# A change to a kernel

A Trainium2 kernel in raw Bass. Each change is traced through the code before it is run; then its result is given, and at the end why.

## The inputs

The reference program's inputs, by name, type and shape:

~~~text
L0_attn_x: float32 [8, 1024, 256]
L0_attn_W_in: float32 [768, 256]
L0_attn_W_out: float32 [256, 256]
L0_ffn_routing_W: float32 [8, 256]
L0_ffn_expert_bias: float32 [8]
L0_ffn_sW1: float32 [256, 128]
L0_ffn_sb1: float32 [128]
L0_ffn_sW2: float32 [128, 256]
L0_ffn_sb2: float32 [256]
L0_ffn_rW1: float32 [8, 256, 128]
L0_ffn_rb1: float32 [8, 128]
L0_ffn_rW2: float32 [8, 128, 256]
L0_ffn_rb2: float32 [8, 256]
L0_c: float32 [8, 256]
L0_wmod: float32 [256, 1536]
~~~

## The kernel

This version passes the check below. Parts that the changes do not touch are left out, as marked.

~~~python
import concourse.bass as bass
from concourse import mybir
from contextlib import ExitStack
import numpy as np
B, S, D = 8, 1024, 256
P = 128
KD = D // P
H, DH = 16, 16
E = 8
NE = E + 1
HID = 4 * D // E
CT = 512
NT = CT // P
CB = S // CT
# ... lines 15 to 19 left out
QS = 32
SPL = 2 * (3 * E + 1)
LQ = 2 * QS
# ... lines 23 to 66 left out
def build(nc, x_d, w_in_d, w_out_d, rout_d, ebias_d, sw1_d, sb1_d, sw2_d, sb2_d,
          rw1_d, rb1_d, rw2_d, rb2_d, c_d, wmod_d, const_d, out_d):
    f32, f32r, bf16 = mybir.dt.float32, mybir.dt.float32r, mybir.dt.bfloat16
    ALU = mybir.AluOpType
    ACT = mybir.ActivationFunctionType
    AX = mybir.AxisListType
    EPS_LN, EPS_DEN = 1e-5, 1e-7
    ctx = ExitStack()
    with ctx:
        def sb(name, shape, dt=f32):
            return ctx.enter_context(nc.sbuf_tensor(name, shape, dt))
        def sem(name):
            return ctx.enter_context(nc.semaphore(name))
        const = sb("const", [P, sum(CONSTS.values()) - CONSTS["cfsel"]])
        cv, at = {}, 0
        for k, n in CONSTS.items():
            if k != "cfsel":
                cv[k] = const[:, at:at + n]
                at += n
        ident = cv["ident"]
        before = cv["before"].unsqueeze(1).to_broadcast([P, NT, E * E])
        after = cv["after"].unsqueeze(1).to_broadcast([P, NT, E * E])
        PC = ("-half", "half", "one", "eps", "1/D") + tuple(range(15, 0, -2))
        pool_c = sb("pool_c", [P, len(PC)])
        cfsel = sb("cfsel", [SPL // 2, E, P], bf16)
        winH = sb("winH", [P, KD, 3 * D], f32r)
# ... lines 93 to 101 stand in the diff
        mods = sb("mods", [P, 4, KD, B])
        gates = sb("gates", [P, 2, D])
        gate_rows = nc.dram_tensor("gate_rows", [B, 2 * D], f32).ap()
        bqkv = sb("bqkv", [P, 6, B])
        b1 = sb("b1", [P, B, NE])
        b1row = sb("b1row", [P, NE])
        blog = sb("blog", [LQ, B])
        xin = sb("xin", [P, XS, NT, D])
        x1 = sb("x1", [P, 2, NT, D])
        ntok = sb("ntok", [P, NT, D])
        stats = sb("stats", [P, 2, NT, 6])
        ms = sb("ms", [P, 2, 12, NT])
        n1H = sb("n1H", [P, KD, CT], f32r)
        n1L = sb("n1L", [P, KD, CT], f32r)
        n2H = sb("n2H", [P, 2, KD, CT], f32r)
        n2L = sb("n2L", [P, 2, KD, CT], f32r)
        NF = 18
        feat = sb("feat", [P, NF, KD, CT])
        K0, K1, Q0, Q1, V0, KS, KT3, KA, KT5, QSQ, QT3, QA, QT5, W = range(14)
        attn = feat[:, W + 1]
        gated = feat[:, W + 3].rearrange("p h (t d) -> p h t d", t=2)
        carry = sb("carry", [P, ND, KD])
        zero = sb("zero", [P, 1])
        prod = sb("prod", [P, CT])
        kcarry = sb("kcarry", [P, 1])
        denom = sb("denom", [P, 2, P])
        logT = sb("logT", [P, CT])
        route = sb("route", [P, 10, NT * E])
        L_, NEG, U, MX, RC, Z, Z2, PL, AC, CF = range(10)
        DN, SP = Z, RC
        pair = prod.rearrange("p (g t e j) -> p g t e j", g=2, t=NT, e=E)
        rank = route[:, L_]
        part = sb("part", [P, 2, NT, E], bf16)
        rest = sb("rest", [P, NT, E])
        split = sb("split", [P, NT, P])
        cfR = sb("cfR", [SPL, CT], f32r)
# ... lines 138 to 145 stand in the diff
        def tmp(n):
            v = flat[:, used[0]:used[0] + n]
            used[0] += n
            return v
        win_rows = tmp(6 * D).rearrange("p (m d) -> p m d", m=6)
# ... lines 151 to 157 stand in the diff
        rt_rows = tmp(D)
        gsign, gneg, gabs, gfull = tmp(2 * D), tmp(2 * D), tmp(2 * D), tmp(2 * D)
        assert used[0] <= NF * KD * CT
        late, at_late = hid.rearrange("p g t -> p (g t)"), [0]
        def tmp_late(n):
            v = late[:, at_late[0]:at_late[0] + n]
            at_late[0] += n
            return v
        w1f = [tmp_late(KD * HID).rearrange("p (k h) -> p k h", k=KD)] \
            + [x1[:, e // (E // 2), e % (E // 2)].rearrange("p (k h) -> p k h", k=KD) for e in range(E)]
        w1f_routed = x1.rearrange("p s t (k h) -> p (s t) k h", k=KD)
        cfself = fin.rearrange("p t d -> p (t d)")
        b1_rows, b1T, eb = tmp_late(HID), tmp_late(NE), tmp_late(1)
        rtF = tmp_late(KD * QS).rearrange("p (k e) -> p k e", k=KD)
        r2f, r2h, r2l = tmp_late(D), tmp_late(D), tmp_late(D)
        assert at_late[0] <= NG * CT and NT * D == KD * HID * (E // 2) and E * P == NT * D
        tr = [ctx.enter_context(nc.psum_tensor(f"tr{k}", [P, CT], f32)) for k in range(2)]
        ring = [ctx.enter_context(nc.psum_tensor(f"ring{k}", [P, CT], f32)) for k in range(2)]
        cfb = ctx.enter_context(nc.psum_tensor("cfb", [P, CT], f32))
        misc = ctx.enter_context(nc.psum_tensor("misc", [P, CT], f32))
        acc = [ctx.enter_context(nc.psum_tensor(f"acc{k}", [P, 2, D], f32)) for k in range(2)]
        x_loaded = [sem(f"x_loaded{p}") for p in range(CB)]
        stored = [sem(f"stored{p}") for p in range(CB)]
        stats_ready = [sem(f"stats{n}_ready") for n in range(2)]
# ... lines 182 to 185 left out
        high_ready = [sem(f"high{n}_ready") for n in range(2)]
        low_ready = [sem(f"low{n}_ready") for n in range(2)]
        ring_filled, ring_copied = sem("ring_filled"), sem("ring_copied")
        clipped = sem("clipped")
        squares = sem("squares")
        even_scaled = sem("q_even_scaled")
        odd_ready = sem("odd_ready")
        weighted = sem("values_weighted")
        weighted5 = sem("values_weighted_order_5")
        scanned = sem("prefix_sums")
        carried, kcarried = sem("carried"), sem("head_sums_carried")
        products = sem("order_products")
        added = sem("orders_added")
        numerator = sem("numerator")
        summed = sem("head_sums")
        ksum_ready, prod_ready = sem("key_prefix_sums"), sem("denominator_products")
        den_ready, den_eps, den_inv = sem("denominators"), sem("denominators_eps"), sem("denominators_inverse")
        inv_spread = sem("inverse_spread")
        attn_ready = sem("attention_ready")
        projected = sem("projected")
        gated_ready = sem("gated")
        x1_ready = sem("x1_ready")
        logits_ready, logT_ready, log_tok = sem("logits"), sem("logits_copied"), sem("logits_by_token")
        log_parts = sem("logit_parts")
        exp_ready, inv2_ready = sem("exp_ready"), sem("inverse_of_2_plus_u")
        score_steps, rank_steps = sem("score_steps"), sem("rank_steps")
# ... lines 212 to 218 stand in the diff
        late_products, late_biases, late_weights = (sem(f"late_{n}") for n in ("bias_products", "biases", "weights"))
        b1_row = sem("expert_biases_of_row")
        gate_loaded = [sem("ga_loaded"), sem("gb_loaded")]
        x_v = x_d.rearrange("b (c t p) d -> b c p t d", c=CB, p=P)
        o_v = out_d.rearrange("b (c t p) d -> b c p t d", c=CB, p=P)
        ALL = dict(norm=True, qkv=True, attn=True, second=True, ffn=True)
        def some(*names):
            return {k: k in names for k in ALL}
        FIRST = [(0, 0, some("norm", "qkv", "attn")), (0, 1, some("norm", "qkv", "attn", "second"))]
        LAST = [(B - 1, 0, some("qkv", "attn", "second", "ffn")), (B - 1, 1, some("attn", "second", "ffn")),
# ... lines 229 to 235 stand in the diff
            return i + (p + n) // CB, (p + n) % CB
        def ring_of(i, p, st):
            names = [u for u in RING if st["ffn" if u[0] == "e" else "qkv"]]
            if st["ffn"]:
                n = USES * CB * i + USES * p - 12
                if isinstance(i, int) and i == B:
                    n = USES * (B * CB - 1) - 12 + NE * (p + 1)
                bank = n % 2 if isinstance(i, int) else p % 2
            else:
                n, bank = 6 * (1 + number(i, p)), 0
            return {u: (n + k, (bank + k) % 2) for k, u in enumerate(names)}
        HALVES = ["k0", "k1", "q0", "q1", "v0", "v1"]
        CHUNK0 = {u: (k, k % 2) for k, u in enumerate(HALVES)}
        def ge(eng, s, value):
            if not isinstance(value, int) or value > 0:
                eng.wait_ge(s, value)
        def xin_of(i, p):
            if isinstance(i, int):
                return xin[:, CB * (i % 2) + p]
            return xin[:, bass.ds(CB * (i % 2) + p, 1)].rearrange("p a t d -> p (a t) d")
        def col(t, i):
            return t[:, i:i + 1] if isinstance(i, int) else t[:, bass.ds(i, 1)]
        def gate(which):
            return gates[:, which:which + 1].to_broadcast([P, 2, D])
# ... lines 260 to 264 left out
        def inv_std(pool, n, i, p):
# ... lines 266 to 271 left out
            nc.gpsimd.tensor_tensor(t(1), m0, m1, ALU.subtract).then_inc(mv_steps[n], 1)
# ... lines 273 to 276 left out
            nc.gpsimd.tensor_tensor(t(5), t(2), k_("1/D", NT), ALU.mult).then_inc(mv_steps[n], 1)
# ... lines 278 to 307 left out
        def normalise_second(dve, i, p):
# ... lines 309 to 311 left out
            for t in range(NT):
                last = nc.vector.tensor_scalar(ntok[:, t], x1[:, p, t], ms[:, 1, 3, t:t + 1], ms[:, 1, 9, t:t + 1],
                                               ALU.subtract, ALU.mult)
# ... lines 315 to 318 left out
        in_win, in_wout, in_small, in_const, in_wmod, in_w1, in_w2, in_r2, in_gates = (
            sem(f"in_{n}") for n in ("win", "wout", "small", "const", "wmod", "w1", "w2", "r2", "gate_rows"))
        s_tr = sem("setup_transposed")
        s_silu, s_scT = sem("setup_silu"), sem("setup_scT")
        s_hi, s_mods, s_modps, s_gps, s_g1, s_g2 = (sem(f"setup_{n}") for n in (
# ... lines 324 to 326 left out
        with nc.Block() as block:
            @block.sync
            def _(sp):
# ... lines 330 to 332 left out
                sp.dma_start(b1_rows[1:NE, :], rb1_d).then_inc(in_small, 16)
# ... lines 334 to 336 left out
                    load(sp, 0, p)
                sp.dma_start(wmod, wmod_d.rearrange("(k p) n -> p k n", p=P)).then_inc(in_wmod, 16)
                sp.dma_start(wout_rows, w_out_d.rearrange("(m p) d -> p m d", p=P)).then_inc(in_wout, 16)
                sp.dma_start(w1f[0], sw1_d.rearrange("(k p) h -> p k h", p=P)).then_inc(in_w1, 16)
                sp.dma_start(w1f_routed.rearrange("p e k h -> p (e k) h"),
                             rw1_d.rearrange("e (k p) h -> p (e k) h", p=P)).then_inc(in_w1, 16)
                sp.wait_ge(s_g2, 1)
                sp.dma_start(gate_rows, gfull[0:B, :]).then_inc(in_gates, 16)
                sp.wait_ge(in_gates, 16)
            @block.gpsimd
            def _(pool):
                for n, what in enumerate(PC):
                    value = {"-half": -0.5, "half": 0.5, "one": 1.0, "eps": EPS_LN, "1/D": 1.0 / D}.get(what) or 2.0 / what
                    nc.gpsimd.memset(pool_c[:, n:n + 1], value).then_inc(s_pow, 1)
                nc.gpsimd.memset(split[:, :, :], 1.0).then_inc(s_pow, 1)
                nc.gpsimd.memset(zero[:, :], 0.0).then_inc(s_pow, 1)
                nc.gpsimd.memset(logT[:, :], 0.0).then_inc(s_pow, 1)
                nc.gpsimd.memset(rtF, 0.0).then_inc(s_pow, 1)
                nc.gpsimd.memset(blog[:, :], 0.0).then_inc(s_pow, 1)
                pool.wait_ge(s_pow, len(PC) + 5)
                for p in range(CB):
                    inv_std(pool, 0, 0, p)
            @block.scalar
# ... lines 360 to 370 stand in the diff
                        act.dma_start(r2f[r + copy * E:r + (copy + 1) * E, :], rb2_d).then_inc(in_r2, 16)
                    act.dma_start(r2f[r + 3 * E:r + 3 * E + 1, :],
                                  sb2_d.rearrange("(a d) -> a d", a=1)).then_inc(in_r2, 16)
                act.wait_ge(in_small, 5 * 16)
                nc.scalar.activation(silu_c[0:B, :], c_rows[0:B, :], ACT.Silu).then_inc(s_silu, 1)
                for m in range(6):
                    act.wait_ge(s_tr, 2 + m)
                    for k in range(KD):
                        last = nc.scalar.activation(winT[:, k, m * P:(m + 1) * P], ring[m % 2][:, k * P:(k + 1) * P],
                                                    ACT.Copy, scale=0.25 if m < 4 else 1.0)
                    last.then_inc(s_winT, 1)
                act.wait_ge(s_winT, 6)
                nc.scalar.activation(winH[:, :, :], winT, ACT.Copy).then_inc(s_hi, 1)
                for m in range(2):
                    act.wait_ge(s_tr, 8 + m)
                    for k in range(KD):
                        last = nc.scalar.activation(wo[:, k, m * P:(m + 1) * P], ring[m % 2][:, k * P:(k + 1) * P],
                                                    ACT.Copy)
                    last.then_inc(s_wo, 1)
                normalise_first(act, 0, 0)
# ... lines 391 to 398 stand in the diff
                dve.wait_ge(s_tr, 1)
                nc.vector.tensor_copy(scT, tr[0][:, 0:KD * B].rearrange("p (k b) -> p k b", k=KD)).then_inc(s_scT, 1)
                dve.wait_ge(s_pow, len(PC) + 5)
                nc.vector.tensor_copy(rtF[:, :, 0:E], tr[0][:, 64:64 + KD * E].rearrange("p (k e) -> p k e", k=KD)).then_inc(s_rtT, 1)
                nc.vector.tensor_copy(b1T, tr[0][:, 128:128 + NE]).then_inc(s_b1T, 1)
                dve.wait_ge(s_rtT, 1)
                nc.vector.tensor_copy(rt[:, :, 0], rtF).then_inc(s_rtT, 1)
                dve.wait_ge(s_rtT, 2)
                nc.vector.tensor_tensor(rt[:, :, 1], rtF, rt[:, :, 0].bitcast(f32), ALU.subtract).then_inc(s_rtT, 1)
                token_stats(dve, 0, 0, 0)
                token_stats(dve, 0, 0, 1)
                dve.wait_ge(s_hi, 1)
                nc.vector.tensor_tensor(winL[:, :, :], winT, winH[:, :, :].bitcast(f32), ALU.subtract)
                dve.wait_ge(s_modps, 1)
                mp = misc[:, 0:4 * KD * B].rearrange("p (v k b) -> p v k b", v=4, k=KD)
                for v in range(4):
                    last = nc.vector.tensor_scalar(mods[:, v], mp[:, v], float(v % 2), None, ALU.add)
                last.then_inc(s_mods, 1)
                dve.wait_ge(s_gps, 1)
                g = acc[0][0:B].rearrange("p g d -> p (g d)")
                nc.vector.tensor_scalar(gsign[0:B], g, 0.0, 2.0, ALU.is_ge, ALU.mult).then_inc(s_g1, 1)
                nc.vector.tensor_scalar(gneg[0:B], g, -1.0, 0.25, ALU.mult, ALU.max).then_inc(s_g1, 1)
                dve.wait_ge(s_g1, 2)
                nc.vector.tensor_tensor(gabs[0:B], g, gneg[0:B], ALU.max).then_inc(s_g1, 1)
# ... lines 423 to 430 stand in the diff
            def _(pe):
                pe.wait_ge(in_const, 32)
                pe.wait_ge(in_small, 5 * 16)
                pe.wait_ge(s_silu, 1)
                for k in range(KD):
                    nc.tensor.transpose(tr[0][:, k * B:(k + 1) * B], silu_c[0:B, k * P:(k + 1) * P], ident[0:B, 0:B])
                    nc.tensor.transpose(tr[0][:, 64 + k * E:64 + (k + 1) * E], rt_rows[0:E, k * P:(k + 1) * P],
                                        ident[0:E, 0:E])
                nc.tensor.transpose(tr[0][:, 128:128 + NE], b1_rows[0:NE, :], ident[0:NE, 0:NE]).then_inc(s_tr, 1)
                pe.wait_ge(in_win, 16)
                for m in range(6):
                    if m >= 2:
                        pe.wait_ge(s_winT, m - 1)
                    for k in range(KD):
                        last = nc.tensor.transpose(ring[m % 2][:, k * P:(k + 1) * P], win_rows[:, m, k * P:(k + 1) * P],
                                                   ident)
                    last.then_inc(s_tr, 1)
                pe.wait_ge(in_wout, 16)
                for m in range(2):
                    pe.wait_ge(s_winT, 5 + m)
                    for k in range(KD):
                        last = nc.tensor.transpose(ring[m % 2][:, k * P:(k + 1) * P], wout_rows[:, m, k * P:(k + 1) * P],
                                                   ident)
# ... lines 454 to 456 left out
                for v, col in enumerate((0, 1, 3, 4)):
                    for ch in range(KD):
                        o = (v * KD + ch) * B
                        for k in range(KD):
                            last = nc.tensor.matmul(misc[:, o:o + B], wmod[:, k, col * D + ch * P:col * D + (ch + 1) * P],
                                                    scT[:, k], start=(k == 0), stop=(k == KD - 1))
                last.then_inc(s_modps, 1)
                gcols = wmod.rearrange("p k (s n) -> p k s n", s=2)[:, :, :, 2 * D:3 * D]
                for k in range(KD):
                    last = nc.tensor.matmul(acc[0][0:B], scT[:, k], gcols[:, k], start=(k == 0), stop=(k == KD - 1))
# ... lines 467 to 478 left out
        def _(sp):
# ... lines 480 to 482 left out
            def load_gate(i, which):
                sp.dma_start(gates[:, which], gate_rows[i, which * D:(which + 1) * D].partition_broadcast(P)) \
# ... lines 485 to 511 left out
        def _(pool):
# ... lines 513 to 544 left out
            def split_weights(i, p):
# ... lines 546 to 558 left out
                then(g.tensor_tensor(rest[:, :, :], cf, part[:, 0], ALU.subtract))
                copy(part[:, 1], rest[:, :, :])
                then(g.tensor_tensor(split[:, :, 2 * E:3 * E], rest[:, :, :], part[:, 1], ALU.subtract))
# ... lines 562 to 572 left out
            def step(i, p, st):
# ... lines 574 to 585 left out
                if st["ffn"]:
# ... lines 587 to 595 left out
        def _(act):
            a = nc.scalar
            def highs(n, i, p):
                c = number(i, p)
                for k in range(KD):
                    act.wait_ge(transposed[n], 2 * c + k + 1)
                    out = n1H[:, k] if n == 0 else n2H[:, p, k]
                    a.activation(out, tr[k][:, :], ACT.Copy,
                                 scale=col(mods[:, 2 * n + 1, k], i)).then_inc(high_ready[n], 1)
            def copy_qkv(i, p, use, half):
                at, bank = use[half]
# ... lines 607 to 611 left out
                a.activation(feat[:, (K0 + p, Q0 + p, V0)[m // 2], m % 2], ring[bank][:, :], ACT.Identity,
                             bias=col(bqkv[:, (2, 3, 0, 1, 4, 5)[m]], i)).then_inc(ring_copied, 1)
# ... lines 614 to 617 left out
                    act.wait_ge(clipped, 2 * c + q + 1)
                    if q == 0:
                        ge(act, summed, 2 * c)
                        ge(act, products, ND * c)
                    a.activation(f(s), f(x), ACT.Square).then_inc(squares, 1)
                else:
                    act.wait_ge(squares, 6 * c + 3 * q + 1)
                    a.activation(f((qa, qb)[which - 1]), f(s), ACT.Square,
                                 bias=cv["biases"][:, which - 1:which]).then_inc(squares, 1)
            def scale_even(i, p):
                c = number(i, p)
                act.wait_ge(squares, 6 * c + 6)
                act.wait_ge(odd_ready, 4 * c + 3)
                a.activation(f(QSQ), f(QSQ), ACT.Copy, scale=GAMMA[1], bias=-0.5 * GAMMA[1]).then_inc(even_scaled, 1)
                a.activation(f(QA), f(QA), ACT.Copy, scale=GAMMA[3], bias=-0.125 * GAMMA[3]).then_inc(even_scaled, 1)
            def row_biases(i, use):
                if use:
                    act.wait_ge(ring_copied, use["e8"][0] + 1)
                a.activation(b1row[:, :], b1[:, i] if isinstance(i, int) else b1[:, bass.ds(i, 1)].rearrange("p a e -> p (a e)"),
                             ACT.Copy).then_inc(b1_row, 1)
            def hidden(i, p, use, e):
                at, bank = use[f"e{e}"]
                act.wait_ge(ring_filled, at + 1)
                if e == 0 and p == 0:
# ... lines 642 to 653 stand in the diff
                ge(act, log_tok, c)
                a.activation(logT[0:LQ, :], misc[0:LQ, :], ACT.Identity, bias=col(blog, i)).then_inc(logT_ready, 1)
            def exps(i, p):
                c = number(i, p)
                act.wait_ge(log_parts, 3 * c + 2)
                ge(act, score_steps, NSCORE * c)
                a.activation(route[:, U], route[:, NEG], ACT.Exp).then_inc(exp_ready, 1)
            def combine_rows(i, p):
                c = number(i, p)
                act.wait_ge(split_T, c + 1)
                a.activation(cfB[:, :], misc[0:SPL // 2, :], ACT.Copy).then_inc(cf_ready, 1)
                a.activation(cfR[:, :], misc[0:SPL, :], ACT.Copy).then_inc(cf_ready, 1)
            def step(i, p, st):
                use = ring_of(i, p, st)
                nxt, prev, exp = later(i, p, 1), later(i, p, -1), later(i, p, -2)
                qkv, attn_, second, ffn = st["qkv"], st["attn"], st["second"], st["ffn"]
# ... lines 670 to 684 stand in the diff
                if attn_:
                    scale_even(i, p)
# ... lines 687 to 693 stand in the diff
                if second:
                    copy_logits(*prev)
                if st["norm"]:
                    normalise_first(act, *later(i, p, 2))
# ... lines 698 to 709 stand in the diff
                        for which in range(3):
                            square(*nxt, q, which)
                if p == 1 and (not isinstance(i, int) or i < B):
                    row_biases(i, use if ffn else None)
                if second:
                    combine_rows(*prev)
            highs(0, 0, 0)
            normalise_first(act, 0, 1)
            for half in HALVES:
                copy_qkv(0, 0, CHUNK0, half)
            for q in range(2):
                for which in range(3):
                    square(0, 0, q, which)
            for i, p, st in FIRST:
                if number(i, p) == 1:
                    act.wait_ge(late_biases, 2)
                step(i, p, st)
            with act.Fori(1, B - 1) as i:
                for p in range(CB):
                    step(i, p, ALL)
            for i, p, st in LAST:
                step(i, p, st)
        @block.vector
        def _(dve):
            v = nc.vector
            def lows(n, i, p):
                c = number(i, p)
                for k in range(KD):
# ... lines 738 to 740 left out
                    v.scalar_tensor_tensor(out=out, in0=tr[k][:, :], scalar=col(mods[:, 2 * n + 1, k], i),
                                           in1=hi.bitcast(f32), op0=ALU.mult, op1=ALU.subtract).then_inc(low_ready[n], 1)
            def clip(i, p, use, q):
                dve.wait_ge(ring_copied, use[("k1", "q1")[q]][0] + 1)
# ... lines 745 to 771 left out
            def prefix(i, p, j):
# ... lines 773 to 780 left out
                for h in range(KD):
                    last = v.tensor_tensor_scan(feat[:, W + n, h], zero[:, 0:1].to_broadcast([P, CT]), feat[:, W + n, h],
                                                carry[:, n, h:h + 1] if p else 0.0, ALU.add, ALU.add)
                last.then_inc(scanned, 1)
            def carry_over(i, p):
                if p == 0:
                    dve.wait_ge(scanned, ND * number(i, p) + ND)
                    v.tensor_copy(carry[:, :, :], feat[:, W:W + ND, :, CT - 1]).then_inc(carried, 1)
# ... lines 789 to 803 left out
            def den_key_sums(i, p):
# ... lines 805 to 809 left out
                v.tensor_tensor_scan(prod[:, :], cv["kshift"].to_broadcast([P, CT]), tr[0][:, :],
                                     kcarry[:, :] if p else 0.0, ALU.add, ALU.add).then_inc(ksum_ready, 1)
            def den_products(i, p):
# ... lines 813 to 815 left out
                if p == 0:
                    v.tensor_copy(kcarry[:, :], prod[:, CT - 1:CT]).then_inc(kcarried, 1)
# ... lines 818 to 851 left out
            def logit_parts(i, p):
# ... lines 853 to 856 left out
                terms = misc.rearrange("p (t q e) -> p t e q", t=NT, q=P // QS)[:, :, 0:E, 0:LQ // QS]
                v.tensor_reduce(route[:, L_].rearrange("p (t e) -> p t e", t=NT), terms, AX.X, ALU.add).then_inc(log_parts, 1)
# ... lines 859 to 870 left out
                at = NRANK * c
                dve.wait_ge(score_steps, NSCORE * c + NSCORE)
                s = route[:, AC].rearrange("p (t e) -> p t e", t=NT)
                others = s.unsqueeze(2).to_broadcast([P, NT, E, E])
                own = s.unsqueeze(3).to_broadcast([P, NT, E, E])
                v.tensor_tensor(pair[:, 0], others, own, ALU.is_ge).then_inc(rank_steps, 1)
                v.tensor_tensor(pair[:, 1], others, own, ALU.is_gt).then_inc(rank_steps, 1)
                dve.wait_ge(rank_steps, at + 1)
                g0, g1 = (pair[:, k].rearrange("p t e j -> p t (e j)") for k in range(2))
                v.tensor_tensor(g0, g0, before, ALU.mult).then_inc(rank_steps, 1)
                dve.wait_ge(rank_steps, at + 2)
                v.tensor_tensor(g1, g1, after, ALU.mult).then_inc(rank_steps, 1)
                dve.wait_ge(rank_steps, at + 4)
                v.tensor_tensor(pair[:, 0], pair[:, 0], pair[:, 1], ALU.add).then_inc(rank_steps, 1)
                dve.wait_ge(rank_steps, at + 5)
                v.tensor_reduce(rank, pair[:, 0].rearrange("p t e j -> p (t e) j"), AX.X,
                                ALU.add).then_inc(rank_steps, 1)
                dve.wait_ge(rank_steps, at + 6)
                ge(dve, split_steps, NSPLIT * c)
                v.scalar_tensor_tensor(out=route[:, CF], in0=rank, scalar=2.0, in1=route[:, AC],
                                       op0=ALU.is_lt, op1=ALU.mult).then_inc(rank_steps, 1)
            def weigh_hidden(i, p, use, e):
                c = number(i, p)
# ... lines 894 to 902 stand in the diff
                dve.wait_ge(gate_loaded[1], 16 * (i + 1))
                ge(dve, stored[1 - p], 16 * (i + p))
                for h in range(2):
                    v.tensor_tensor(fin[:, 2 * h:2 * h + 2], acc[h][:, :, :], gate(1), ALU.mult).then_inc(ffn_gated, 1)
            def step(i, p, st):
                use = ring_of(i, p, st)
                nxt, prev, exp, after2 = later(i, p, 1), later(i, p, -1), later(i, p, -2), later(i, p, 2)
                norm, qkv, attn_, second, ffn = (st[k] for k in ("norm", "qkv", "attn", "second", "ffn"))
# ... lines 911 to 924 stand in the diff
                    weigh(i, p, 0)
                expert(1)
                if attn_:
                    weigh(i, p, 1)
                    weigh(i, p, 2)
                if second:
                    normalise_second(dve, *prev)
                if attn_:
                    weigh(i, p, 3)
# ... lines 934 to 940 stand in the diff
                    prefix(i, p, 0)
                    prefix(i, p, 1)
                expert(3)
                if attn_:
                    prefix(i, p, 2)
                if qkv:
                    clip(*nxt, use, 0)
                    clip(*nxt, use, 1)
                if second:
                    logit_parts(*prev)
                if attn_:
                    den_key_sums(i, p)
                    prefix(i, p, 3)
                    den_products(i, p)
                if second:
                    inverse2(*prev)
# ... lines 957 to 963 stand in the diff
                    order_product(i, p, 1)
                    order_product(i, p, 2)
                expert(5)
                if attn_:
                    order_product(i, p, 3)
                    invert(i, p)
# ... lines 970 to 976 stand in the diff
                expert(8)
                if attn_:
                    finish_numerator(i, p)
                    divide(i, p)
                if ffn:
                    output(*exp)
                if qkv:
                    odd(*nxt, 0)
                    odd(*nxt, 1)
            def low_weights():
                nc.vector.tensor_tensor(w1L[:, 0], w1f[0], w1H[:, 0].bitcast(f32), ALU.subtract).then_inc(late_weights, 1)
                nc.vector.tensor_tensor(w1L[:, 1:NE], w1f_routed, w1H[:, 1:NE].bitcast(f32),
                                        ALU.subtract).then_inc(late_weights, 1)
                dve.wait_ge(in_r2, 8 * 16)
                nc.vector.tensor_copy(r2[:, :], r2f[0:SPL, :]).then_inc(s_r2, 1)
                dve.wait_ge(s_r2, 1)
                nc.vector.tensor_tensor(r2l[0:SPL, :], r2f[0:SPL, :], r2[:, :].bitcast(f32), ALU.subtract).then_inc(s_r2, 1)
                nc.vector.tensor_scalar(r2h[0:SPL, :], r2[:, :].bitcast(f32), cv["rowmask"][0:SPL, 0:1], None,
                                        ALU.mult).then_inc(s_r2, 1)
                dve.wait_ge(s_r2, 3)
                nc.vector.scalar_tensor_tensor(out=r2[:, :], in0=r2l[0:SPL, :], scalar=cv["rowmask"][0:SPL, 1:2],
                                               in1=r2h[0:SPL, :], op0=ALU.mult, op1=ALU.add).then_inc(s_r2, 1)
                nc.vector.tensor_copy(cfsel[:, :, :], cfself[0:SPL // 2, :].rearrange("p (e m) -> p e m", e=E)).then_inc(late_weights, 1)
            def biases_out():
                dve.wait_ge(late_products, 1)
                v.tensor_tensor(b1.rearrange("p b m -> p m b"), cfb[:, 0:NE * B].rearrange("p (m b) -> p m b", m=NE),
                                b1T.unsqueeze(2).to_broadcast([P, NE, B]), ALU.add).then_inc(late_biases, 1)
# ... lines 1004 to 1024 left out
        def _(pe):
            mm = nc.tensor.matmul
# ... lines 1027 to 1037 left out
            def split_product(out, wH, wL, xH, xL):
                terms = [(wH[k], xH[k]) for k in range(KD)] + [(wH[k], xL[k]) for k in range(KD)] \
                    + [(wL[k], xH[k]) for k in range(KD)]
                for n, (w, x) in enumerate(terms):
                    last = mm(out, w, x, start=(n == 0), stop=(n == len(terms) - 1))
                return last
            halves = lambda t: [t[:, k] for k in range(KD)]
            def project(i, p, use, half):
# ... lines 1046 to 1048 left out
                at, bank = use[half]
                ge(pe, ring_copied, at - 1)
# ... lines 1051 to 1054 left out
            def route_logits(i, p):
# ... lines 1056 to 1060 left out
                terms = [(k, x) for k in range(KD) for x in (n2H, n2L)]
                for n, (k, x) in enumerate(terms):
                    last = mm(misc[0:LQ, :], rt[:, k].rearrange("p g e -> p (g e)"), x[:, p, k], start=(n == 0),
                              stop=(n == len(terms) - 1))
# ... lines 1065 to 1071 left out
            def head_sums(i, p, q, behind_second):
# ... lines 1073 to 1083 left out
                for n, h in order:
                    g_, r = ROWS[n, h]
                    last = mm(tr[q][g_ * QS:(g_ + 1) * QS, :],
# ... lines 1087 to 1089 left out
            def denominators(i, p):
# ... lines 1091 to 1093 left out
                for t in range(NT):
                    last = mm(misc[t * QS:(t + 1) * QS, 0:P], cv["densum"],
                              prod[:, t * P:(t + 1) * P], start=True, stop=True)
                last.then_inc(den_ready, 1)
            def spread_inverse(i, p):
                c = number(i, p)
                pe.wait_ge(den_inv, c + 1)
                for k in range(KD):
                    for t in range(NT):
                        last = mm(tr[k][:, t * P:(t + 1) * P], cv["headsel"][:, (t * KD + k) * P:(t * KD + k + 1) * P], denom[:, 1],
                                  start=True, stop=True)
                    last.then_inc(inv_spread, 1)
            def project_out(i, p):
                c = number(i, p)
                pe.wait_ge(attn_ready, 2 * c + 2)
                for t in range(NT):
                    for k in range(KD):
                        last = mm(tr[t // 2][:, (t % 2) * D:(t % 2 + 1) * D], attn[:, k, t * P:(t + 1) * P], wo[:, k],
# ... lines 1112 to 1115 left out
                c = number(i, p)
                pe.wait_ge(split_steps, NSPLIT * c + NSPLIT)
                if behind_attn:
                    pe.wait_ge(den_eps, c + 2)
                else:
                    pe.wait_ge(log_parts, 3 * c + 1)
                for t in range(NT):
                    last = nc.tensor.transpose(misc[:, t * P:(t + 1) * P], split[:, t], ident)
                last.then_inc(split_T, 1)
            def expert_up(i, p, use, e):
                at, bank = use[f"e{e}"]
                pe.wait_ge(ring_copied, at - 1)
                split_product(ring[bank][:, :], halves(w1H[:, e]), halves(w1L[:, e]),
                              halves(n2H[:, p]), halves(n2L[:, p])).then_inc(ring_filled, 1)
            def spread_weights(i, p, e):
                mm(cfb[:, :], cfsel[:, e - 1], cfB[:, :], start=True, stop=True).then_inc(cfb_ready, 1)
            def second_biases(i, p):
                c = number(i, p)
                pe.wait_ge(cf_ready, 2 * c + 2)
                ge(pe, ffn_gated, 2 * c)
                for t in range(NT):
                    mm(acc[t // 2][:, t % 2], cfR[:, t * P:(t + 1) * P], r2[:, :], start=(t % 2 == 0), stop=False,
                       skip_group_check=True)
            def expert_down(i, p, use, e):
# ... lines 1140 to 1156 stand in the diff
                nxt, prev, exp = later(i, p, 1), later(i, p, -1), later(i, p, -2)
                qkv, attn_, second, ffn = st["qkv"], st["attn"], st["second"], st["ffn"]
                def expert(e):
                    if ffn:
                        if e + 2 < NE:
                            expert_up(*exp, use, e + 2)
                        expert_down(*exp, use, e)
                if ffn:
                    expert_up(*exp, use, 0)
                    expert_up(*exp, use, 1)
                    second_biases(*exp)
                if qkv:
                    transposes(0, *nxt)
                if isinstance(i, int) and number(i, p) == 0:
                    bias_products()
                expert(0)
                if qkv:
                    for half in HALVES[:4]:
                        project(*nxt, use, half)
                expert(1)
                if second:
                    transposes(1, *prev, behind_norm=qkv)
                expert(2)
# ... lines 1180 to 1188 left out
                if qkv:
                    project(*nxt, use, "v0")
                    project(*nxt, use, "v1")
                expert(4)
                if attn_:
                    denominators(i, p)
                expert(5)
                if attn_:
                    spread_inverse(i, p)
                expert(6)
                expert(7)
                expert(8)
                if attn_:
                    project_out(i, p)
                if second:
                    combine_by_expert(*prev, attn_)
            def bias_products():
                for e in range(NE):
                    for k in range(KD):
                        mm(cfb[:, e * B:(e + 1) * B], w1f[e][:, k], mods[:, 2, k], start=(k == 0), stop=(k == KD - 1))
                for k in range(KD):
                    last = mm(cfb[0:E, 128:128 + B], rtF[:, k, 0:E], mods[:, 2, k], start=(k == 0), stop=(k == KD - 1))
                last.then_inc(late_products, 1)
            transposes(0, 0, 0)
            for half in HALVES:
                project(0, 0, CHUNK0, half)
# ... lines 1215 to 1220 stand in the diff
            with pe.Fori(2, B - 1) as i:
                for p in range(CB):
                    step(i, p, ALL)
            for i, p, st in LAST:
                step(i, p, st)
_INS = ['L0_attn_x', 'L0_attn_W_in', 'L0_attn_W_out', 'L0_ffn_routing_W', 'L0_ffn_expert_bias', 'L0_ffn_sW1',
        'L0_ffn_sb1', 'L0_ffn_sW2', 'L0_ffn_sb2', 'L0_ffn_rW1', 'L0_ffn_rb1', 'L0_ffn_rW2', 'L0_ffn_rb2', 'L0_c',
        'L0_wmod']
def kernel(**inputs):
    import concourse.bacc as _bacc
    from concourse.bass_utils import run_bass_kernel_spmd as _run
    nc = _bacc.Bacc("TRN2", target_bir_lowering=False, num_devices=1)
    arrays, args = {}, []
    for name in _INS:
        a = np.ascontiguousarray(inputs[name])
        arrays[f"in_{name}"] = a
        args.append(nc.dram_tensor(f"in_{name}", a.shape, mybir.dt.from_np(a.dtype), kind="ExternalInput").ap())
    a = constants()
    arrays["in_constants"] = a
    args.append(nc.dram_tensor("in_constants", a.shape, mybir.dt.float32, kind="ExternalInput").ap())
    args.append(nc.dram_tensor("out", (B, S, D), mybir.dt.float32, kind="ExternalOutput").ap())
    build(nc, *args)
    r = _run(nc, [arrays], core_ids=[0])
    return r.results[0]["out"]
~~~

## The check

Each version is built for the chip and then run in the instruction-level simulator with its race detector on. The run must end, and the outputs must be finite and agree with the reference within bounds. A version can fail by a data race, a semaphore race, a deadlock, NaN or inf, wrong values, a read of memory that it has not written, or a refusal by the build. The simulator fills memory that was never written with NaN and refuses most reads of bytes that still belong to an earlier tile.

## Change 1, to the kernel above

~~~diff
--- before.py
+++ after.py
@@ -93,9 +93,7 @@
         winL = sb("winL", [P, KD, 3 * D], f32r)
         w1H = sb("w1H", [P, NE, KD, HID], f32r)
         w1L = sb("w1L", [P, NE, KD, HID], f32r)
-        w2 = sb("w2", [P, E // 2 + 1, D])
-        w2H = sb("w2H", [P, E // 2, D], f32r)
-        w2L = sb("w2L", [P, E // 2, D], f32r)
+        w2 = sb("w2", [P, NE, D])
         wo = sb("wo", [P, KD, D])
         rt = sb("rt", [P, KD, 2, QS], f32r)
         r2 = sb("r2", [SPL, D], f32r)
@@ -138,8 +136,6 @@
         cfB = sb("cfB", [SPL // 2, CT], bf16)
         NG = 3
         hid = sb("hid", [P, NG, CT])
-        hidH = sb("hidH", [P, CT], f32r)
-        hidL = sb("hidL", [P, CT], f32r)
         fin = sb("fin", [P, NT, D])
         flat = feat[:, :, :, :].rearrange("p n h t -> p (n h t)")
         used = [0]
@@ -151,7 +147,6 @@
         winT = tmp(KD * 3 * D).rearrange("p (k e) -> p k e", k=KD)
         wout_rows = tmp(2 * D).rearrange("p (m d) -> p m d", m=2)
         wmod = tmp(KD * 6 * D).rearrange("p (k n) -> p k n", k=KD)
-        w2f = tmp(E // 2 * D).rearrange("p (e d) -> p e d", e=E // 2)
         c_rows = tmp(D)
         silu_c = tmp(D)
         scT = tmp(KD * B).rearrange("p (k b) -> p k b", k=KD)
@@ -212,7 +207,6 @@
         split_steps = sem("split_steps")
         split_T, cf_ready = sem("combine_transposed"), sem("combine_rows")
         cfb_ready, hidw_ready = sem("combine_spread"), sem("hidden_weighted")
-        hidH_ready, hidL_ready = sem("hidden_high"), sem("hidden_low")
         expert_done = sem("expert_done")
         ffn_gated, fin_ready = sem("ffn_gated"), sem("output_ready")
         NSCORE, NRANK, NSPLIT, NMV = 19, 7, 7, (11, 9)
@@ -229,7 +223,6 @@
                 (B, 0, some("second", "ffn")), (B, 1, some("ffn"))]
         RING = ["e0", "e1", "e2", "k0", "k1", "q0", "q1", "e3", "e4", "e5", "v0", "v1", "e6", "e7", "e8"]
         USES = len(RING)
-        SPLIT = range(0, E, 2)
         def number(i, p):
             return CB * i + p
         def later(i, p, n):
@@ -360,11 +353,8 @@
             def _(act):
                 act.dma_start(const[:, :], const_d[:, 0:at]).then_inc(in_const, 16)
                 act.dma_start(cfself, const_d[:, at:at + E * P]).then_inc(in_const, 16)
-                rw2 = rw2_d.rearrange("(a o) h d -> h o a d", o=2)
-                act.dma_start(w2f[:, 0], sw2_d).then_inc(in_w2, 16)
-                act.dma_start(w2f[:, 1:E // 2], rw2[:, 1, 0:E // 2 - 1]).then_inc(in_w2, 16)
-                act.dma_start(w2[:, 0:E // 2], rw2[:, 0]).then_inc(in_w2, 16)
-                act.dma_start(w2[:, E // 2], rw2_d[E - 1]).then_inc(in_w2, 16)
+                act.dma_start(w2[:, 0], sw2_d).then_inc(in_w2, 16)
+                act.dma_start(w2[:, 1:NE], rw2_d.rearrange("e h d -> h e d")).then_inc(in_w2, 16)
                 for half in range(2):
                     r = half * (SPL // 2)
                     for copy in range(3):
@@ -391,8 +381,6 @@
                 act.wait_ge(in_w1, 32)
                 nc.scalar.activation(w1H[:, 0], w1f[0], ACT.Copy)
                 nc.scalar.activation(w1H[:, 1:NE], w1f_routed, ACT.Copy).then_inc(s_hi, 1)
-                act.wait_ge(in_w2, 64)
-                nc.scalar.activation(w2H[:, :, :], w2f, ACT.Copy).then_inc(s_hi, 1)
                 act.wait_ge(s_wo, 2)
             @block.vector
             def _(dve):
@@ -423,8 +411,6 @@
                 dve.wait_ge(s_g1, 3)
                 nc.vector.scalar_tensor_tensor(out=gfull[0:B], in0=gsign[0:B], scalar=-1.0, in1=gabs[0:B],
                                                op0=ALU.add, op1=ALU.mult).then_inc(s_g2, 1)
-                dve.wait_ge(s_hi, 3)
-                nc.vector.tensor_tensor(w2L[:, :, :], w2f, w2H[:, :, :].bitcast(f32), ALU.subtract)
                 dve.wait_ge(s_bias, 1)
                 nc.vector.tensor_copy(bqkv[:, :, :], misc[:, 128:128 + 6 * B].rearrange("p (m b) -> p m b", m=6))
             @block.tensor
@@ -642,12 +628,6 @@
                     act.wait_ge(b1_row, i + 1)
                 a.activation(hid[:, e % NG], ring[bank][:, :], ACT.Silu,
                              bias=b1row[:, e:e + 1]).then_inc(ring_copied, 1)
-            def hidden_high(i, p, use, e):
-                if e == 0:
-                    act.wait_ge(ring_copied, use["e0"][0] + 1)
-                else:
-                    act.wait_ge(hidw_ready, E * number(i, p) + e)
-                a.activation(hidH[:, :], hid[:, e % NG], ACT.Copy).then_inc(hidH_ready, 1)
             def copy_logits(i, p):
                 c = number(i, p)
                 act.wait_ge(logits_ready, c + 1)
@@ -670,15 +650,11 @@
                 def silu(e):
                     if ffn:
                         hidden(*exp, use, e)
-                def high(e):
-                    if ffn:
-                        hidden_high(*exp, use, e)
                 def copy(half):
                     if qkv:
                         copy_qkv(*nxt, use, half)
                 silu(0)
                 silu(1)
-                high(0)
                 if qkv:
                     highs(0, *nxt)
                 silu(2)
@@ -687,7 +663,6 @@
                 for half in HALVES[:4]:
                     copy(half)
                 silu(3)
-                high(2)
                 if second:
                     highs(1, *prev)
                 silu(4)
@@ -698,12 +673,10 @@
                 if second:
                     exps(*prev)
                 silu(5)
-                high(4)
                 copy("v0")
                 copy("v1")
                 silu(6)
                 silu(7)
-                high(6)
                 silu(8)
                 if qkv:
                     for q in range(2):
@@ -894,9 +867,6 @@
                 dve.wait_ge(ring_copied, use[f"e{e}"][0] + 1)
                 dve.wait_ge(cfb_ready, E * c + e)
                 v.tensor_tensor(hid[:, e % NG], hid[:, e % NG], cfb[:, :], ALU.mult).then_inc(hidw_ready, 1)
-            def hidden_low(i, p, e):
-                dve.wait_ge(hidH_ready, len(SPLIT) * number(i, p) + e // 2 + 1)
-                v.tensor_tensor(hidL[:, :], hid[:, e % NG], hidH[:, :].bitcast(f32), ALU.subtract).then_inc(hidL_ready, 1)
             def output(i, p):
                 c = number(i, p)
                 dve.wait_ge(expert_done, NE * c + NE)
@@ -911,14 +881,10 @@
                 def expert(e):
                     if ffn:
                         weigh_hidden(*exp, use, e)
-                def low(e):
-                    if ffn:
-                        hidden_low(*exp, e)
                 if second:
                     residual(*prev)
                 if second:
                     token_stats(dve, 1, *prev)
-                low(0)
                 if qkv:
                     lows(0, *nxt)
                 if attn_:
@@ -934,7 +900,6 @@
                 expert(2)
                 if norm:
                     token_stats(dve, 0, *after2)
-                low(2)
                 if second:
                     lows(1, *prev)
                 if attn_:
@@ -957,7 +922,6 @@
                 expert(4)
                 if attn_:
                     prefix(i, p, 4)
-                low(4)
                 if attn_:
                     carry_over(i, p)
                     order_product(i, p, 0)
@@ -970,7 +934,6 @@
                 expert(6)
                 if attn_:
                     order_product(i, p, 4)
-                low(6)
                 if second:
                     choose(*prev)
                 expert(7)
@@ -1140,17 +1103,13 @@
                 c = number(i, p)
                 if e:
                     pe.wait_ge(hidw_ready, E * c + e)
+                else:
+                    pe.wait_ge(ring_copied, use["e0"][0] + 1)
                 if e < E:
                     spread_weights(i, p, e + 1)
-                if e in SPLIT:
-                    pe.wait_ge(hidL_ready, len(SPLIT) * c + e // 2 + 1)
-                    terms = ((hidH, w2H), (hidH, w2L), (hidL, w2H))
-                else:
-                    terms = ((hid[:, e % NG], w2),)
                 for t in range(NT):
-                    for x, w in terms:
-                        last = mm(acc[t // 2][:, t % 2], x[:, t * P:(t + 1) * P], w[:, e // 2], start=False,
-                                  stop=(e == E), skip_group_check=True)
+                    last = mm(acc[t // 2][:, t % 2], hid[:, e % NG, t * P:(t + 1) * P], w2[:, e], start=False,
+                              stop=(e == E), skip_group_check=True)
                 last.then_inc(expert_done, 1)
             def step(i, p, st):
                 use = ring_of(i, p, st)
@@ -1215,6 +1174,7 @@
             for i, p, st in FIRST:
                 step(i, p, st)
             pe.wait_ge(late_weights, 3)
+            pe.wait_ge(in_w2, 32)
             pe.wait_ge(s_r2, 4)
             for p in range(CB):
                 step(1, p, ALL)
~~~

### Trace

1. Hunks in order.
   - Buffers: `w2` goes from 5 to 9 slots of D; `w2H` and `w2L` disappear.
   - `hidH` and `hidL` disappear.
   - Setup scratch `w2f` disappears, so `c_rows` and later `tmp` slices move down inside `feat`.
   - Semaphores `hidH_ready` and `hidL_ready`, and `SPLIT`, disappear.
   - Scalar-queue loads: four DMAs on `in_w2` become two.
   - Setup ACT loses the `in_w2` wait of 64, the `w2H` copy and the third `s_hi` increment; setup DVE loses the wait for `s_hi` 3 and the `w2L` subtraction.
   - Main ACT loses `hidden_high` and the calls `high(0/2/4/6)`; main DVE loses `hidden_low` and `low(0/2/4/6)`.
   - `expert_down` on PE waits for `ring_copied` at e=0 and always multiplies `hid[:, e % NG]` by `w2[:, e]`.
   - PE gains `pe.wait_ge(in_w2, 32)` after FIRST.

2. Shapes and contents of `w2`. HID = 4*256/8 = 128, so `sw2_d` fills `w2[:, 0]` on all 128 partitions. `rw2_d.rearrange("e h d -> h e d")` is [128, 8, 256] and so is `w2[:, 1:NE]`. Expert e ≥ 1 therefore reads rw2[e-1]. The old tables agree: w2f[1] was rw2[1] for e=2, `w2[:, 0]` was rw2[0] for e=1, and `w2[:, 4]` was rw2[7] for e=8. All nine slots are written. Runs are 1 KiB, 1024 of them in the larger copy, far under the 65,535 per-engine descriptor bound.

3. Is `w2` complete before its first read? FIRST contains no "ffn", so `expert_down` first runs in `step(1, 0, ALL)`. Just before it stands `pe.wait_ge(in_w2, 32)`. Two DMAs give 16 each, total 32. The Trainium skill's DMA page warns that an intermediate count on a semaphore shared by two transfers says nothing about which has landed; here the wait is for the full sum of both, and no printed line adds further to `in_w2`. Later reads, in the Fori and in LAST, sit behind it on the same PE queue.

4. Does another consumer still depend on the removed setup waits? `s_hi` now ends at 2: one from `winH`, one from `w1H[:, 1:NE]`. The remaining printed wait is `dve.wait_ge(s_hi, 1)` for `winL`, met by the first. The old DVE wait for 3 also put DVE behind `w1H`, which `low_weights` reads in the next stage. Lines 1004-1024, around the call of `low_weights`, are left out, so a wait there cannot be read. The setup code sits inside `with nc.Block()`, and other setup results cross its end with no increment of their own: `winL` to PE, and the final `bqkv` copy, which has no operation after it, from DVE to ACT's `copy_qkv`. The block end orders those crossings, and `w1H` crosses in the same way, with `low_weights` in the following stage. This is the least directly printed of the orders.

5. Scratch shift. Losing 4*256 floats moves `c_rows`, `silu_c`, `scT`, `rt_rows` and the gate slices to lower offsets. Each `tmp` call advances `used[0]`, so slices stay disjoint, and the total shrinks under the assert. Under its own name `feat` is written only by the main stage. No new overlap.

6. The new wait at e=0. For i=1, p=0: n = 30+0-12 = 18, so e0 has at=18, e1 19, e2 20. CHUNK0 uses 0..5, step (0,0) uses 6..11, step (0,1) uses 12..17; 18 is the next free number. PE in `expert(0)` calls `expert_up(2)`, which waits `ring_copied` ≥ 19; `expert_down(0)` then waits for 18+1 = 19, the same value. The count is raised only by ACT, in order: copy 18 is `silu(0)` and writes `hid[:, 0]`. A middle trip, i=4, p=1: 120+15-12 = 123, wait 124, again `silu(0)`. The last step (B,1): 15*15-12+9*2 = 231, wait 232. The preceding (B,0) covers 222..230, consistent.

7. Could that wait hang? `silu(0)` waits `ring_filled` for at+1, from `expert_up(0)`, which PE issues at the start of the step. Nothing in `expert_down(0)` precedes it. The old PE wait sat further down the chain (silu, high, low), so the new one is met earlier. The removed pairs go together: no printed wait on `hidH_ready` or `hidL_ready` survives. `hidw_ready` keeps its DVE increments and its PE wait E*c+e.

8. For e ≥ 1, is `hid` weighted before PE reads it? `weigh_hidden` waits `ring_copied` for e, then `cfb_ready`, writes in place and increments `hidw_ready`; PE waits E*c+e. For c=0, e=2 that is 2, DVE's second increment. e=0 is never weighted, and DVE calls `expert` only from 1. Correct data at each even e as well as odd.

9. New hazard: PE now reads `hid` slots of even e directly. When does ACT overwrite them? `silu(3)` writes slot 0 after `ring_filled` of e3. PE issues `expert_up(3)` inside `expert(1)`, after `expert_down(0)`. The tensor-engine page of the Trainium skill says matmuls start and complete in program order, so a filled ring for e3 means the reads of slot 0 ended. Middle: `silu(7)` writes slot 1 after `expert_up(7)` in `expert(5)`, behind `expert_down(4)`. Across steps: e8 lies in slot 2, e6 in 0, e7 in 1; the next step's `expert_up(0)` stands after `expert_down(8)`. All reuse is ordered.

10. `cfb` reuse: `spread_weights(e+1)` still follows the wait for hidw E*c+e, so DVE has read `cfb`. At e=0 the earlier user is weight 8 of the previous chunk, which `expert_down(8)` awaited. `acc`: `second_biases` opens each bank and waits `ffn_gated`; the downs accumulate behind it and DVE reads only at `expert_done` NE*c+NE. One increment per call remains.

11. Did high or low shield anything else? Candidates are `feat`, `n2H`, `ntok`, `prod` and `route`. The steps in FIRST run norm, qkv, attn and second with ffn off, hence without any high or low, so those stages had to carry their own waits for the accesses exercised there. Steady reuse of `n2H[:, p]`: the slot's previous expert users ended a step before, ahead of `transposes(1, ...)` on PE, and ACT's `highs` waits `transposed`. The route tile's ACT write waits `log_parts` and `score_steps`. `choose` writing `prod` comes after `invert` of the same step; the waits in `invert` and `copy_qkv` are left out.

12. Legality: fp32 `hid` with fp32 `w2` and 256 columns is what odd experts already issued; half a bank per t. Precision rises rather than falls. SBUF shrinks.

13. Weighing: no fault is established. The riskiest new access is PE reading `hid[:, 0]` straight from ACT; it closes with `pe.wait_ge(ring_copied, use["e0"][0] + 1)` for the write, and with `expert_up(*exp, use, e + 2)` standing behind the previous down for the reuse. Residual doubt lies in left-out lines that the removed ACT and DVE waits could have covered. The forecast is a pass.

Verdict before the run: it passes the check (chance of passing: 91 in 100).

### Result

The version passed the check. It also gave the right result on a Trainium2 chip.

## Why change 1 passed

A near version failed with a data race:

~~~text
RaceCondition: Single-core race (core 0)
READ(w2) without proper synchronization with prior op WRITE(w2) that updates in_w2 to 16, but this READ only waited on in_w2 >= 0. The prior op is SDMA packets on HWDGE queue of Activation (qActDynamicHW) engines 0,1,2,3,4,5,6,7,8,9,10,11,12,13,14,15 (#2 on engine 0).
Prior Instruction I-129 : ACT DMACopy out=[dt.float32@w2_set:[[2304, 128], [1, 256]]] in=[dt.float32@in_L0_ffn_sW2_set:[[256, 128], [1, 256]]] queue=qActDynamicHW mode=Copy oob_is_err=True cce_op=AluOpType.bypass single_packet=False ant_dge_precooked=True  update:S[in_w2]+=16
[cut]
~~~

From that version to this one:

~~~diff
--- before.py
+++ after.py
@@ -1175,4 +1175,5 @@
                 step(i, p, st)
             pe.wait_ge(late_weights, 3)
+            pe.wait_ge(in_w2, 32)
             pe.wait_ge(s_r2, 4)
             for p in range(CB):
~~~

The place most easily broken is PE's first read of `w2`. In the kernel before the change ACT ran `act.wait_ge(in_w2, 64)`, the sum of four loads at 16 each, inside the setup block, and later stages came behind that block. The change removes that wait along with the `w2H` copy and loads `w2` by two DMAs, so nothing in the setup code waits for `in_w2` any more. The line that restores the order is `pe.wait_ge(in_w2, 32)` after FIRST, ahead of `step(1, p, ALL)`, where `expert_down` first runs.

The near version differs by that line alone, and its message reports a READ of `w2` that "only waited on in_w2 >= 0" against the ACT DMA from `in_L0_ffn_sW2`. Its row step of 2304 is 9 × 256, the new `w2`. The reading instruction is cut; it is likely the first `expert_down` matmul.

The deciding rule comes from a skill page: only a DMA's full semaphore increment shows that its data has landed, and an intermediate count shared by two transfers does not say which one has. Two loads at 16 make 32, so that wait covers both. The new direct reads of `hid` for even experts hold through the `ring_copied` wait at e=0, `hidw_ready` for later e, and the in-order matmuls before each slot is refilled.

The trace in hindsight. The forecast was right. Step 3 decided it: it found `pe.wait_ge(in_w2, 32)` before the first reader and required the full sum, the line whose lack failed the near version. Steps 6, 8 and 9 close the other real risk, and their values 18, 123, 231 and 222..230 recount correctly.

Step 10 is false for the first trip: "At e=0 the earlier user is weight 8 of the previous chunk". At c=0 the earlier user of `cfb` is `bias_products`, read by `biases_out`. ACT's `act.wait_ge(late_biases, 2)` ahead of step (0, 1), followed by PE's later `ring_copied` waits, puts that read first, though the rest of `biases_out` and its call are not printed.

Steps 4 and 11 rested partly on left-out lines, as they say; the pass settles those doubts for the simulator, and the correct chip run shows no harm there.

To carry over. When a change removes a conversion step that also held the wait for a DMA load, check that the new direct reader waits, before its first read, for the full sum of all loads on that semaphore.
